# A change to a kernel

A Trainium2 kernel in raw Bass. Each change is traced through the code before it is run; then its result is given, and at the end why.

## The inputs

The reference program's inputs, by name, type and shape:

~~~text
x: float32 [2, 1024, 256]
ctx_1024: float32 [2, 64, 256]
g_xattn: float32 [1]
g_ffn: float32 [1]
L0_xattn_Wq: float32 [256, 16, 64]
L0_xattn_bq: float32 [16, 64]
L0_xattn_Wk: float32 [256, 16, 64]
L0_xattn_bk: float32 [16, 64]
L0_xattn_Wv: float32 [256, 16, 64]
L0_xattn_bv: float32 [16, 64]
L0_xattn_Wo: float32 [16, 64, 256]
L0_xattn_bo: float32 [256]
L0_ffn_W_gate_router: float32 [256, 8]
L0_ffn_expert_bias: float32 [8]
L0_ffn_Wg: float32 [8, 256, 192]
L0_ffn_Wu: float32 [8, 256, 192]
L0_ffn_Wd: float32 [8, 192, 256]
L0_ffn_Wg_s: float32 [256, 192]
L0_ffn_Wu_s: float32 [256, 192]
L0_ffn_Wd_s: float32 [192, 256]
~~~

## The kernel

This version passes the check below. Parts that the changes do not touch are left out, as marked.

~~~python
from contextlib import ExitStack
import concourse.bass as bass
from concourse import mybir
F32 = mybir.dt.float32
F32R = mybir.dt.float32r
I32 = mybir.dt.int32
U32 = mybir.dt.uint32
ALU = mybir.AluOpType
ACT = mybir.ActivationFunctionType
AX_X = mybir.AxisListType.X
P = 128
B, SEQ, D = 2, 1024, 256
KV = 64
H, DH = 16, 64
HP = H // 2
HK = H * KV
KC = D // P
E, F = 8, 192
FH = F // 2
TOKENS = B * SEQ
T = TOKENS // P
TB = SEQ // P
TOPK = 2
SLOT_TILES = (TOKENS * TOPK + E * (P - 1)) // P
Q = SLOT_TILES + 1
RING = 4
TURNS = 2
# ... lines 28 to 35 stand in the diff
ROUTE_EPS = 1e-20
FAR = 8192.0
BIG = 3.0e38
def flamingo_layer(nc, x, ctx_kv, g_xattn, g_ffn, Wq, bq, Wk, bk, Wv, bv, Wo, bo,
                   W_router, expert_bias, Wg, Wu, Wd, Wg_s, Wu_s, Wd_s, out):
    stack = ExitStack()
    with stack:
        def sb(name, shape, dt=F32):
            return stack.enter_context(nc.sbuf_tensor(name, shape, dt))
        def sem(name):
            return stack.enter_context(nc.semaphore(name))
# ... lines 47 to 55 left out
        q_sum = sb("q_sum", [P, HP])
# ... lines 57 to 64 stand in the diff
        gates = sb("gates", [P, 2])
        tgate = sb("tgate", [P, 2])
        half_tgf = sb("half_tgf", [P, 1])
# ... lines 68 to 83 left out
        pT_lo = sb("pT_lo", [P, HP, P], F32R)
# ... lines 85 to 90 left out
        silu_first = sb("silu_first", [P, 1])
        rstd2 = sb("rstd2", [P, 1])
        shift2 = sb("shift2", [P, 1])
        xn2 = sb("xn2", [P, KEEP, ROW])
        xn2T_hi = [sb(f"xn2T_hi{q}", [P, KC, P], F32R) for q in range(2)]
        xn2T_lo = [sb(f"xn2T_lo{q}", [P, KC, P], F32R) for q in range(2)]
        tanh_g = sb("tanh_g", [P, F])
# ... lines 98 to 105 stand in the diff
        upper_f = late_hid[:, 0, 0:P]
        upper = sb("upper", [P, P], F32R)
        ones_r = sb("ones_r", [P, P], F32R)
        before = sb("before", [P, E, E])
# ... lines 110 to 117 left out
        mask = sb("mask", [P, T, E], F32R)
        carry = sb("carry", [P, E], F32R)
# ... lines 120 to 130 left out
        tile_off = sb("tile_off", [1, Q])
# ... lines 132 to 138 stand in the diff
        xg = [probs[:, RING * D + k * ROW:RING * D + (k + 1) * ROW] for k in range(RING - 1)]
        xg.append(pT_hi[:, :, :].rearrange("p c s -> p (c s)")[:, 0:ROW].bitcast(F32))
# ... lines 141 to 154 left out
        raw_ds = fb("raw_ds", [FH, 2, D])
# ... lines 156 to 163 left out
        bank = [stack.enter_context(nc.psum_tensor(f"bank{i}", [P, 512], F32)) for i in range(2, 8)]
        scores_ps = stack.enter_context(nc.psum_tensor("scores_ps", [P, HK], F32))
# ... lines 166 to 168 left out
        rank_at, count_ps = route[:, 0:4 * E], route[:, 32:32 + E]
# ... lines 170 to 172 left out
        lhT_ps = pT_ps
        late_ps = [scores_ps[:, 0:512], scores_ps[:, 512:1024], att_ps]
# ... lines 175 to 178 left out
        rows_dram = nc.dram_tensor("rows_dram", [(PAD_TILE + 1) * P, ROW], F32, kind="Internal").ap()
# ... lines 180 to 190 left out
        const_route = sem("const_route")
# ... lines 192 to 195 left out
        rank_ps_done = sem("rank_ps_done")
# ... lines 197 to 202 stand in the diff
        pads_put = sem("pads_put")
# ... lines 204 to 208 left out
        gathered = [sem(f"gathered{k}") for k in range(RING)]
        scattered = [sem(f"scattered{k}") for k in range(RING)]
# ... lines 211 to 217 left out
        ehT_hi_done = sem("ehT_hi_done")
# ... lines 219 to 225 stand in the diff
        plane1_added = sem("plane1_added")
        late_read = sem("late_read")
# ... lines 228 to 244 left out
        wsh_hi_done = sem("wsh_hi_done")
        wsh_done = sem("wsh_done")
# ... lines 247 to 274 left out
        tanh_done = sem("tanh_done")
# ... lines 276 to 283 stand in the diff
        w_hi_done = sem("w_hi_done")
# ... lines 285 to 287 left out
        GC = HP // NG
        FOLD_JOBS = HP // 2
        B_BANKS = [bank[i] for i in (0, 1, 2, 4, 5)]
# ... lines 291 to 294 left out
        def expert_loop(eng, step):
            turns = (SLOT_TILES - 5 - 2 * RING) // (TURNS * RING)
# ... lines 297 to 315 left out
        def after(eng, s, n):
            if not isinstance(n, int) or n > 0:
                eng.wait_ge(s, n)
        def store(eng, c):
            b, t = c // (TB // 2), 2 * c % TB
            eng.dma_start(out[b, t * P:(t + 2) * P, :].rearrange("(t p) d -> p t d", p=P),
                          x_sb[:, 2 * c:2 * c + 2, :]).then_inc(out_stored, 16)
# ... lines 323 to 335 stand in the diff
            sp.dma_start(ctx_sb[:, :], ctx_kv.rearrange("b s d -> (b s) d")).then_inc(ld_ctx, 16)
# ... lines 337 to 352 left out
            sp.dma_start(raw_sh[:, :, 2 * F:], W_router.rearrange("(k p) e -> p k e", p=P)).then_inc(ld_sh, 16)
# ... lines 354 to 360 stand in the diff
                for half, W in enumerate((Wg, Wu)):
# ... lines 362 to 364 left out
            sp.dma_start(rows_dram[PAD_TILE * P:(PAD_TILE + 1) * P, :], pad_rows[:, :]).then_inc(pads_put, 16)
            for n in range(4):
                if n < 2:
                    sp.wait_ge(w_lo_done, E - 1 + n)
                else:
# ... lines 370 to 376 stand in the diff
            for r in range(KEEP):
                sp.wait_ge(rows_put[r], 16 * TOPK * T // KEEP)
            sp.wait_ge(pads_put, 16 * (E + 1))
            def expert_step(j, k, i):
                n = j + RING
                if k % RING == 0 and in_tiles(n):
                    sp.load(src_regs, tile_src[0:1, bass.ds(n, RING)])
                    sources[:] = [sp.snap(r, min_val=0, max_val=PAD_TILE * P) for r in src_regs]
                if in_tiles(n):
# ... lines 386 to 394 stand in the diff
                sp.wait_ge(scattered[r], 16 * len(range(r, SLOT_TILES, RING)))
            sp.wait_ge(late_added, NB)
# ... lines 397 to 400 left out
        def _(pool):
# ... lines 402 to 407 left out
            nc.gpsimd.affine_select(out=ident[:, :], in_=ident[:, :], compare_op=ALU.not_equal, fill=1.0,
                                    base=0, pattern=[[-1, P]], channel_multiplier=1).then_inc(const_step, 1)
# ... lines 410 to 414 left out
            nc.gpsimd.iota(iota_e[:, :], [[1, E]], base=0, channel_multiplier=0,
                           allow_small_or_imprecise_dtypes=True).then_inc(const_route, 1)
            nc.gpsimd.iota(base_tiles[:, :], [[REGION, E]], base=0, channel_multiplier=0,
                           allow_small_or_imprecise_dtypes=True).then_inc(const_route, 1)
            nc.gpsimd.iota(iota_q[:, :], [[1, Q]], base=0, channel_multiplier=0,
                           allow_small_or_imprecise_dtypes=True).then_inc(const_route, 1)
            nc.gpsimd.memset(xn2[:, :, D:ROW], 0.0).then_inc(pad_ready, 1)
            nc.gpsimd.memset(pad_rows[:, :], 0.0).then_inc(pad_ready, 1)
            pool.wait_ge(pad_ready, 2)
            nc.gpsimd.iota(pair_row[:, :], [[TOPK * P, T]], base=0, channel_multiplier=TOPK,
                           allow_small_or_imprecise_dtypes=True).then_inc(const_route, 1)
# ... lines 426 to 435 stand in the diff
                ts = slice(b * TB, (b + 1) * TB)
                pool.wait_ge(mv1_done, (b + 1) * TB)
                nc.gpsimd.tensor_scalar(ve1[:, ts], mv1[:, ts, 1], LN_EPS, None, ALU.add).then_inc(ln1_step, 1)
# ... lines 439 to 441 left out
                nc.gpsimd.tensor_tensor(shift1[:, ts], mv1[:, ts, 0], rstd1[:, ts], ALU.mult).then_inc(ln1_step, 1)
                pool.wait_ge(ln1_step, 4 * b + 3)
                nc.gpsimd.tensor_scalar(shift1[:, ts], shift1[:, ts], -1.0, 1.0, ALU.mult, ALU.add).then_inc(ln1_step, 1)
# ... lines 445 to 454 left out
            def put_batch(b, part=slice(None)):
                pool.wait_ge(slot_done, b + 1)
                pool.wait_ge(payload_done, b + 1)
                for t in list(range(*BATCHES[b]))[part]:
                    put_rows(t)
# ... lines 460 to 468 left out
            def step(t, q):
# ... lines 470 to 500 left out
                if t == 13:
                    put_batch(2, slice(2, 3))
                if t == 14:
                    put_batch(3, slice(0, 1))
                if t == 15:
# ... lines 506 to 513 stand in the diff
            def expert_step(j, k, i):
                s = j - 2
                ks = (k - 2) % RING
                if in_tiles(s):
                    pool.wait_ge(ycopy_done, s + 1)
                    pool.sem_inc(pool_held, 1)
                    nc.gpsimd.indirect_dma_start(routed_dram[:, :], bass.IndirectOffsetOnAxis(ap=sct_idx[(k - 2) % (2 * RING)][:, 0:1], axis=0),
                                                 y_sb[ks][:, :], None, bounds_check=TOPK * TOKENS - 1,
                                                 oob_is_err=False).then_inc(scattered[ks], 16)
                if isinstance(j, int) and 0 <= j < NB // 2:
# ... lines 524 to 532 stand in the diff
            nc.scalar.activation(tgate[:, :], gates[:, :], ACT.Tanh).then_inc(gates_done, 1)
            act.wait_ge(gates_done, 1)
            nc.scalar.activation(half_tgf[:, :], tgate[:, 1:2], ACT.Copy, scale=0.5).then_inc(gates_done, 1)
            for j in range(HP // 2):
                act.wait_ge(q_beta_done, j + 1)
                for c in (2 * j, 2 * j + 1):
                    nc.scalar.activation(WqT[:, c, :], bank[j][:, (c % 2) * D:(c % 2 + 1) * D], ACT.Identity,
                                         scale=DH ** -0.5, bias=q_beta[:, c:c + 1]).then_inc(wqT_done, 1)
            for kc in range(KC):
                for j in range(FOLD_JOBS):
                    n = kc * FOLD_JOBS + j
                    act.wait_ge(A_ps, n + 1)
                    nc.scalar.activation(fold_cols(A_hi[:, :, kc, :], j), fold_ps(n), ACT.Copy).then_inc(A_hi_done, 1)
            act.wait_ge(ln1_step, 4)
            def B_high(pairs):
                for c in pairs:
                    act.wait_ge(B_ps, c + 1)
                    nc.scalar.activation(B_hi[:, :, c, :], B_BANKS[c % 5][:, :].rearrange("p (b d) -> p b d", b=B),
                                         ACT.Copy, scale=tgate[:, 0:1]).then_inc(B_hi_done, 1)
            def between(t):
# ... lines 553 to 561 stand in the diff
            def gates_of_shared(v):
                act.wait_ge(h_done, v + 1)
                nc.scalar.activation(exp_neg[:, v, :], h_ps[:, 2 * F:2 * F + E], ACT.Exp,
                                     scale=-1.0).then_inc(logit_done, 1)
                after(act, gact_done, v)
                nc.scalar.activation(tanh_g[:, :], h_ps[:, 0:F], ACT.Tanh, scale=0.5).then_inc(tanh_done, 1)
            def second_norm(w):
# ... lines 569 to 571 left out
                nc.scalar.activation(xn2[:, w % KEEP, 0:D], x_sb[:, w, :], ACT.Identity,
                                     scale=rstd2[:, 0:1], bias=shift2[:, 0:1]).then_inc(xn2_done, 1)
            def high_xn2(w, q):
                act.wait_ge(x2T_done, w + 1)
# ... lines 576 to 586 stand in the diff
                scores_first = t < 2
# ... lines 588 to 611 left out
                if inside(n):
                    after(act, xT_done, n - 1)
                    nc.scalar.activation(xn[1 - q][:, :], x_sb[:, n, :], ACT.Identity,
                                         scale=rstd1[:, n:n + 1], bias=shift1[:, n:n + 1]).then_inc(xn_done, 1)
# ... lines 616 to 624 left out
                if 2 + E <= t < 6 + E:
# ... lines 626 to 629 left out
                    nc.scalar.activation(Wd_hi[:, 4 * n:4 * n + 4, :], raw_d[n % 2][:, :, :], ACT.Copy).then_inc(wd_hi_done, 1)
            token_loop(step, between)
            def late_copy(z):
                act.wait_ge(late_done, z + 1)
# ... lines 634 to 654 stand in the diff
                if in_tiles(n):
                    act.wait_ge(gT_done, n + 1)
                    after(act, eh_done, n - 1)
                    nc.scalar.activation(xnT_hi[(k + 1) % 2][:, :, :], gT_ps[(k + 1) % 2][:, 0:D].rearrange("p (k s) -> p k s", k=KC),
                                         ACT.Copy).then_inc(gT_hi_done, 1)
                if in_tiles(j):
                    act.wait_ge(eh_done, j + 1)
                    after(act, ehid_done, j)
                    nc.scalar.activation(gate_act[:, :], eh_ps[k % 2][:, 0:F], ACT.Silu).then_inc(esilu_done, 1)
                if in_tiles(d):
                    act.wait_ge(ehT_done, d + 1)
# ... lines 666 to 675 stand in the diff
        @block.vector
        def _(dve):
            dve.wait_ge(ctxT_ps, 1)
            nc.vector.tensor_copy(ctxT[:, :, :], bank[0][:, 0:KC * P].rearrange("p (k s) -> p k s", k=KC)).then_inc(ctxT_done, 1)
            nc.vector.tensor_scalar(bias_cols[:, 0:HP], bank[0][:, 256:256 + HP], DH ** -0.5 / D, None, ALU.mult).then_inc(ctxT_done, 1)
# ... lines 681 to 713 left out
            def finish_v():
                dve.wait_ge(zeroed, 3)
                for g in range(NG):
                    dve.wait_ge(kv_ps, NG + g + 1)
                    pairs = slice(g * GC, (g + 1) * GC)
                    for p in range(2):
                        rows = slice(64 * p, 64 * p + 64)
                        nc.vector.tensor_tensor(vT[rows, pairs, :, 64 * p:64 * p + 64],
                                                bank[4 + g][rows, :].rearrange("q (c b k) -> q c b k", b=B, k=KV),
                                                bias_cols[rows, 2 * HP + g * GC:2 * HP + (g + 1) * GC].unsqueeze(2).unsqueeze(3)
                                                .to_broadcast([64, GC, B, KV]), ALU.add).then_inc(kv_done, 1)
            def B_low(pairs):
                for c in pairs:
                    dve.wait_ge(B_hi_done, c + 1)
                    nc.vector.scalar_tensor_tensor(out=B_lo[:, :, c, :],
                                                   in0=B_BANKS[c % 5][:, :].rearrange("p (b d) -> p b d", b=B),
                                                   scalar=tgate[:, 0:1], in1=B_hi[:, :, c, :].bitcast(F32),
                                                   op0=ALU.mult, op1=ALU.subtract).then_inc(B_done, 1)
            def shared_low():
# ... lines 733 to 741 stand in the diff
            def chain(ins):
                steps[0] += 1
                ins.then_inc(route_step, 1)
                dve.wait_ge(route_step, steps[0])
            def choose(b):
                a, z = BATCHES[b]
                g = z - a
                part = score_at[:, 0:g * E].rearrange("p (t e) -> p t e", e=E)
                first = e_at[:, 0:g * TOPK].rearrange("p (t k) -> p t k", k=TOPK)
                dve.wait_ge(logit_done, z)
                chain(nc.vector.tensor_scalar(part, exp_neg[:, a:z, :], 1.0, None, ALU.add))
                chain(nc.vector.reciprocal(part, part))
                chain(nc.vector.tensor_tensor(choice[:, 0:g, :], part,
                                              expert_b[:, :].unsqueeze(1).to_broadcast([P, g, E]), ALU.add))
                for t in range(g):
                    largest = nc.vector.max(top[:, t, :], choice[:, t, :])
                chain(largest)
                for t in range(g):
                    index = nc.vector.max_index(top_e[:, t, :], top[:, t, :], choice[:, t, :])
                chain(index)
                nc.vector.tensor_tensor(first[:, :, 0], top_e[:, 0:g, 0], top_e[:, 0:g, 1], ALU.min)
                chain(nc.vector.tensor_tensor(first[:, :, 1], top_e[:, 0:g, 0], top_e[:, 0:g, 1], ALU.max))
                chain(nc.vector.tensor_tensor(hot[:, a:z, :, :], iota_e[:, :].unsqueeze(1).unsqueeze(1).to_broadcast([P, g, TOPK, E]),
                                              first.unsqueeze(3).to_broadcast([P, g, TOPK, E]), ALU.is_equal))
                r = a % KEEP
                n = min(g, KEEP - r)
                after(dve, rows_put[(z - 1) % KEEP], 16 * TOPK * ((z - 1) // KEEP))
                put = nc.vector.tensor_copy(xn2[:, r:r + n, D:D + TOPK], first[:, 0:n, :])
                if n < g:
                    put = nc.vector.tensor_copy(xn2[:, 0:g - n, D:D + TOPK], first[:, n:g, :])
                put.then_inc(payload_done, 1)
                with nc.allow_low_precision(reason="sums of zeros and ones"):
# ... lines 774 to 780 stand in the diff
                g = z - a
                rank = rank_at[:, 0:g * E].rearrange("p (t e) -> p t e", e=E)
                dve.wait_ge(rank_ps_done, b + 1)
                chain(nc.vector.tensor_tensor(hot_val[:, a:z, :, :], hot[:, a:z, :, :],
                                              rank.unsqueeze(2).to_broadcast([P, g, TOPK, E]), ALU.mult))
                with nc.allow_low_precision(reason="row numbers, whole and under 2 ** 15"):
                    nc.vector.tensor_reduce(slot_i[:, a:z, :], hot_val[:, a:z, :, :], AX_X, ALU.add).then_inc(slot_done, 1)
                if last:
                    return
                dve.wait_ge(mask_done, b + 1)
                chain(nc.vector.tensor_reduce(part_ps, mask[:, a:z, :].bitcast(F32).rearrange("p t e -> p e t"), AX_X, ALU.add))
                nc.vector.tensor_tensor(carry[:, :], part_ps, carry[:, :].bitcast(F32), ALU.add).then_inc(carry_done, 1)
                dve.wait_ge(carry_done, b + 2)
            def tables():
                chain(nc.vector.tensor_scalar(count_i[:, :], count_ps, float(P - 1), None, ALU.add))
                chain(nc.vector.tensor_scalar(count_i[:, :], count_i[:, :], P.bit_length() - 1, None, ALU.logical_shift_right))
                chain(nc.vector.tensor_copy(ctiles_ps, count_i[:, :]))
                chain(nc.vector.tensor_tensor(tiles_ps, ctiles_ps, base_tiles[:, :], ALU.subtract))
                chain(nc.vector.tensor_tensor(start_prod[:, :, :], before[:, :, :],
# ... lines 800 to 806 stand in the diff
                chain(nc.vector.tensor_tensor(tile_gap[:, :, :], cmp_ps[0:1, :, :],
                                              gap[0:1, :].unsqueeze(1).to_broadcast([1, Q, E]), ALU.mult))
                chain(nc.vector.tensor_reduce(tile_off[:, :], tile_gap[:, :, :], AX_X, ALU.add))
                chain(nc.vector.tensor_tensor(tile_off[:, :], tile_off[:, :], iota_q[0:1, :], ALU.add))
                nc.vector.tensor_scalar(tile_src[:, :], tile_off[:, :], float(PAD_TILE), float(P), ALU.min,
                                        ALU.mult).then_inc(tile_src_done, 1)
                chain(nc.vector.tensor_reduce(tile_e[:, :], cmp_ps, AX_X, ALU.add))
# ... lines 814 to 819 stand in the diff
                                               op0=ALU.add, op1=ALU.mult).then_inc(gact_done, 1)
                dve.wait_ge(gact_done, v + 1)
                nc.vector.tensor_tensor(late_hid[:, v, :], gate_act[:, :], h_ps[:, F:2 * F], ALU.mult).then_inc(hid_done, 1)
            def low_xn2(w, q):
# ... lines 824 to 835 stand in the diff
                dve.wait_ge(xn_done, t + 1)
                nc.vector.tensor_tensor(x_sb[:, t, :], att_ps[:, 0:D], x_sb[:, t, :], ALU.add).then_inc(x2_done, 1)
                dve.wait_ge(x2_done, t + 1)
                after(dve, mv2_done, t)
# ... lines 840 to 843 left out
            def step(t, q):
# ... lines 845 to 861 left out
                if inside(m):
                    dve.wait_ge(exp_done, m + 1)
                    after(dve, inv_done, m)
                    nc.vector.tensor_reduce(row_sum[:, :], prob[1 - q][:, :].rearrange("p (h k) -> p h k", k=KV),
                                            AX_X, ALU.add).then_inc(sum_done, 1)
                    dve.wait_ge(sum_done, m + 1)
                    after(dve, norm_done, m)
                    nc.vector.reciprocal(row_inv[:, :], row_sum[:, :]).then_inc(inv_done, 1)
                if t == -1:
# ... lines 871 to 876 stand in the diff
                if inside(u):
                    dve.wait_ge(scores_done, u + 1)
                    after(dve, sub_done, u)
# ... lines 880 to 882 left out
                if inside(u):
                    dve.wait_ge(max_done, u + 1)
                    after(dve, pT_done, 2 * t + 2)
                    nc.vector.tensor_tensor(prob[q][:, :].rearrange("p (h k) -> p h k", k=KV), sc,
                                            row_max[:, :].unsqueeze(2).to_broadcast([P, H, KV]),
                                            ALU.subtract).then_inc(sub_done, 1)
                for b, (_, z) in enumerate(BATCHES):
                    if z + 1 == t:
# ... lines 891 to 916 stand in the diff
            def pick():
                chain(nc.vector.tensor_tensor(hot_val[:, :, :, :], hot[:, :, :, :],
                                              score[:, :, :].unsqueeze(2).to_broadcast([P, T, TOPK, E]), ALU.mult))
# ... lines 920 to 927 left out
            def expert_step(j, k, i):
# ... lines 929 to 950 left out
                if in_tiles(c):
                    dve.wait_ge(ey_done, c + 1)
                    after(dve, scattered[kc], 16 * ring_turn(j, k, i, -2))
                    nc.vector.tensor_copy(y_sb[kc][:, :], ey_ps[k % 2][:, 0:D]).then_inc(ycopy_done, 1)
                if in_tiles(d):
                    dve.wait_ge(ehT_hi_done, d + 1)
                    nc.vector.tensor_tensor(hT_lo[:, :, :], ehT_ps[kx][0:FH, 0:2 * P].rearrange("p (k s) -> p k s", k=2),
                                            hT_hi[:, :, :].bitcast(F32), ALU.subtract).then_inc(ehT_lo_done, 1)
            expert_loop(dve, expert_step)
# ... lines 960 to 981 stand in the diff
        def _(pe):
# ... lines 983 to 988 left out
            def project(W_sb, loaded):
                for g in range(NG):
                    pe.wait_ge(*loaded[g])
                    for c in range(g * GC, (g + 1) * GC):
                        for k in range(KC):
                            mm = nc.tensor.matmul(bank[4 + g][:, (c % GC) * P:(c % GC + 1) * P],
# ... lines 995 to 1021 left out
            def fold_v():
                pe.wait_ge(kv_done, 4 * NG)
                for c in range(HP):
                    after(pe, B_done, c - 4)
                    for b in range(B):
# ... lines 1027 to 1029 left out
                        mm = nc.tensor.matmul(B_BANKS[c % 5][:, b * D:(b + 1) * D], vT[:, c, b, :], Wo_sb[:, c, :],
                                              start=(c > 0), stop=True)
                    mm.then_inc(B_ps, 1)
            def between(t):
# ... lines 1034 to 1040 stand in the diff
                nc.tensor.matmul(out_ap, a_hi, b_hi, start=first, stop=False)
                nc.tensor.matmul(out_ap, a_hi, b_lo, start=False, stop=False)
                return nc.tensor.matmul(out_ap, a_lo, b_hi, start=False, stop=last)
            def shared_up(v, q):
                pe.wait_ge(x2T_lo_done, v + 1)
                after(pe, hid_done, v)
                after(pe, logit_done, v)
                for k in range(KC):
                    mm = split_product(h_ps[:, 0:2 * F + E], xn2T_hi[q][:, k, :], xn2T_lo[q][:, k, :],
                                       Wsh_hi[:, k, :], Wsh_lo[:, k, :], k == 0, k == KC - 1)
# ... lines 1051 to 1067 stand in the diff
                pe.wait_ge(mask_done, b + 1)
                pe.wait_ge(carry_done, b + 1)
                nc.tensor.matmul(rank_at[:, 0:g * E], upper[:, :], mask[:, a:z, :].rearrange("p t e -> p (t e)"),
                                 start=True, stop=False, skip_group_check=True)
                for n in range(1, g):
                    nc.tensor.matmul(rank_at[:, n * E:g * E], ones_r[:, :], mask[:, a:z - n, :].rearrange("p t e -> p (t e)"),
                                     start=False, stop=False, skip_group_check=True)
                nc.tensor.matmul(rank_at[:, 0:g * E], ones_r[:, :], carry[:, :].unsqueeze(1).to_broadcast([P, g, E]),
                                 start=False, stop=True, skip_group_check=True).then_inc(rank_ps_done, 1)
            def transpose_xn2(w):
                pe.wait_ge(xn2_done, w + 1)
                pe.wait_ge(xT_lo_done, min(w + 4, T))
                for k in range(KC):
                    mm = nc.tensor.transpose(xT_ps[:, k * P:(k + 1) * P], xn2[:, w % KEEP, k * P:(k + 1) * P], ident[:, :])
# ... lines 1082 to 1092 left out
            def step(t, q):
                u, v, w = t + 2, t - 2, t - 1
                if inside(u):
# ... lines 1096 to 1098 left out
                    for k in range(KC):
                        mm = nc.tensor.transpose(xT_ps[:, k * P:(k + 1) * P], xn[q][:, k * P:(k + 1) * P], ident[:, :])
# ... lines 1101 to 1103 left out
                if inside(t):
                    pe.wait_ge(norm_done, t + 1)
                    for h in range(2):
                        after(pe, pT_lo_done, 2 * t - 1 + h)
                        for c in range(4):
                            mm = nc.tensor.transpose(pT_ps[h][:, c * P:(c + 1) * P],
                                                     prob[q][:, (4 * h + c) * P:(4 * h + c + 1) * P], ident[:, :])
                        mm.then_inc(pT_done, 1)
# ... lines 1112 to 1117 stand in the diff
                    pe.wait_ge(xT_lo_done, u + 1)
                    after(pe, sub_done, u)
                    b = u // TB
                    for half in range(2):
                        cols = slice(half * 512, half * 512 + 512)
                        acc = scores_ps[:, cols]
                        for k in range(KC):
                            mm = split_product(acc, xnT_hi[q][:, k, :], xnT_lo[q][:, k, :],
# ... lines 1126 to 1133 left out
            shared_up(T - 2, T % 2)
            pe.wait_ge(pT_lo_done, 2 * T)
            late_transpose(0)
# ... lines 1137 to 1153 stand in the diff
            late_down(NB - 1)
# ... lines 1155 to 1157 left out
            pe.wait_ge(late_read, NB)
# ... lines 1159 to 1223 left out
~~~

## The check

Each version is built for the chip and then run in the instruction-level simulator with its race detector on. The run must end, and the outputs must be finite and agree with the reference within bounds. A version can fail by a data race, a semaphore race, a deadlock, NaN or inf, wrong values, a read of memory that it has not written, or a refusal by the build. The simulator fills memory that was never written with NaN and refuses most reads of bytes that still belong to an earlier tile.

## Change 1, to the kernel above

~~~diff
--- before.py
+++ after.py
@@ -28,8 +28,10 @@
 ROW = D + 4
 REGION = T + 1
 PAD_TILE = E * REGION
-BATCHES = [(0, 4), (4, 7), (7, 10), (10, 12), (12, 14), (14, 16)]
-NB = 12
+BATCHES = [(0, 4), (4, 7), (7, 10), (10, 12), (12, 14), (14, 15), (15, 16)]
+COUNTED = 3
+PAD_ROWS = T - BATCHES[COUNTED][1] + 1
+NB = 11
 PLANE = 4
 KEEP = 8
 LN_EPS = 1e-5
@@ -57,8 +59,8 @@
         q_beta = sb("q_beta", [P, HP])
         Wsh_hi = sb("Wsh_hi", [P, KC, 2 * F + E], F32R)
         Wsh_lo = sb("Wsh_lo", [P, KC, 2 * F + E], F32R)
-        Wds_hi = sb("Wds_hi", [FH, 2, D], F32R)
-        Wds_lo = sb("Wds_lo", [FH, 2, D], F32R)
+        Wds = sb("Wds", [FH, 2, D])
+        lhT = [sb(f"lhT{q}", [FH, 2, P]) for q in range(2)]
         ident = sb("ident", [P, P])
         bo_row = sb("bo_row", [1, D])
         half_row = sb("half_row", [1, P])
@@ -98,8 +100,7 @@
         gate_act = sb("gate_act", [P, F])
         hid = sb("hid", [P, F])
         late_hid = sb("late_hid", [P, T, F])
-        lhT_hi, lhT_lo = [[pT_lo[0:FH, 4 * q + 2 * n:4 * q + 2 * n + 2, :] for q in range(2)] for n in range(2)]
-        hT_hi, hT_lo = lhT_hi[0], lhT_lo[0]
+        hT_hi, hT_lo = [pT_lo[0:FH, 2 * n:2 * n + 2, :] for n in range(2)]
         iota_e = sb("iota_e", [P, E])
         iota_q = sb("iota_q", [P, Q])
         base_tiles = sb("base_tiles", [P, E])
@@ -132,7 +133,8 @@
         tile_src = sb("tile_src", [1, Q], I32)
         tile_row = sb("tile_row", [1, RING + Q + RING], I32)
         pad_row = sb("pad_row", [1, E], I32)
-        low_tiles = sb("low_tiles", [1, 1], I32)
+        low_turns = sb("low_turns", [1, RING], I32)
+        ring_ahead = sb("ring_ahead", [1, RING])
         pad_rows = sb("pad_rows", [P, ROW])
         sct_idx = [sb(f"sct_idx{k}", [P, 1], I32) for k in range(2 * RING)]
         y_sb = [probs[:, k * D:(k + 1) * D] for k in range(RING)]
@@ -197,6 +199,7 @@
         slot_done = sem("slot_done")
         carry_done = sem("carry_done")
         count_ps_done = sem("count_ps_done")
+        pads_ps_done = sem("pads_ps_done")
         pad_row_done = sem("pad_row_done")
         pad_ready = sem("pad_ready")
         rows_put = [sem(f"rows_put{r}") for r in range(KEEP)]
@@ -219,7 +222,7 @@
         ehT_lo_done = sem("ehT_lo_done")
         ey_done = sem("ey_done")
         ycopy_done = sem("ycopy_done")
-        low_tiles_done = sem("low_tiles_done")
+        low_turns_done = sem("low_turns_done")
         plane0_loaded = [sem(f"plane0_loaded{c}") for c in range(T // PLANE)]
         plane1_loaded = [sem(f"plane1_loaded{c}") for c in range(CHUNKS)]
         plane0_added = sem("plane0_added")
@@ -276,8 +279,7 @@
         gact_done = sem("gact_done")
         hid_done = sem("hid_done")
         lhT_ps_done = sem("lhT_ps_done")
-        lhT_hi_done = sem("lhT_hi_done")
-        lhT_lo_done = sem("lhT_lo_done")
+        lhT_done = sem("lhT_done")
         late_done = sem("late_done")
         late_added = sem("late_added")
         raw_loaded = [sem("raw_loaded0"), sem("raw_loaded1")]
@@ -323,13 +325,14 @@
         def load_plane(eng, k, t, n, loaded):
             rows = routed_dram[t * TOPK * P:(t + n) * TOPK * P, :].rearrange("(t p k) d -> p t k d", p=P, k=TOPK)
             eng.dma_start(plane[k][:, t:t + n, :], rows[:, :, k, :]).then_inc(loaded, 16)
-        def put_pads(eng, part):
-            regs = [eng.alloc_register(f"pad{r}") for r in range(E // 2)]
+        def put_pads(eng):
+            regs = [eng.alloc_register(f"pad{r}") for r in range(E)]
             eng.wait_ge(pad_row_done, 1)
-            eng.load(regs, pad_row[0:1, part * E // 2:(part + 1) * E // 2])
+            eng.load(regs, pad_row[0:1, :])
             for r in regs:
-                at = eng.snap(r, min_val=0, max_val=(PAD_TILE - 1) * P)
-                eng.dma_start(rows_dram[bass.ds(at, P), :], pad_rows[:, :]).then_inc(pads_put, 16)
+                at = eng.snap(r, min_val=0, max_val=(PAD_TILE - PAD_ROWS) * P)
+                eng.dma_start(rows_dram[bass.ds(at, PAD_ROWS * P), :].rearrange("(p r) d -> p r d", r=PAD_ROWS),
+                              pad_rows[:, :].unsqueeze(1).to_broadcast([P, PAD_ROWS, ROW])).then_inc(pads_put, 16)
         block = stack.enter_context(nc.Block())
         @block.sync
         def _(sp):
@@ -354,7 +357,8 @@
             sp.dma_start(raw_ds[:, :, :], Wd_s.rearrange("(k p) d -> p k d", p=FH)).then_inc(ld_sh, 16)
             sp.dma_start(x_sb[:, TB:T, :], x[1].rearrange("(t p) d -> p t d", p=P)).then_inc(ld_x[1], 16)
             sp.wait_ge(B_done, HP)
-            sp.wait_ge(wsh_done, 2)
+            sp.wait_ge(wsh_done, 1)
+            sp.wait_ge(wsh_hi_done, 2)
             for e in range(E):
                 q = e % 2
                 after(sp, w_lo_done, e - 1)
@@ -370,7 +374,7 @@
                     sp.wait_ge(wd_lo_done, n - 1)
                 sp.dma_start(raw_d[n % 2][:, :, :],
                              Wd[2 * n:2 * n + 2].rearrange("e (k p) d -> p (e k) d", p=FH)).then_inc(ld_d[n % 2], 16)
-            put_pads(sp, 0)
+            put_pads(sp)
             src_regs = [sp.alloc_register(f"src{r}") for r in range(RING)]
             sources = []
             sp.wait_ge(tile_src_done, 1)
@@ -386,9 +390,11 @@
                     after(sp, sct_idx_done, j + 1)
                     sp.dma_start(xg[k % RING][:, :], rows_dram[bass.ds(sources[k % RING], P), :]).then_inc(gathered[k % RING], 16)
             expert_loop(sp, expert_step)
-            sp.wait_ge(low_tiles_done, 1)
-            low_rows = sp.value_load(low_tiles[0:1, 0:1], min_val=TOKENS // P + RING, max_val=SLOT_TILES + RING)
-            sp.wait_ge(ycopy_done, low_rows)
+            sp.wait_ge(low_turns_done, 1)
+            turns = [sp.value_load(low_turns[0:1, r:r + 1], min_val=16 * (TOKENS // P // RING), max_val=16 * (SLOT_TILES // RING + 1))
+                     for r in range(RING)]
+            for r in range(RING):
+                sp.wait_ge(scattered[r], turns[r])
             for c in range(T // PLANE):
                 load_plane(sp, 0, c * PLANE, PLANE, plane0_loaded[c])
             for r in range(RING):
@@ -426,10 +432,12 @@
             nc.gpsimd.memset(pad_rows[:, D + TOPK:D + TOPK + 1], FAR).then_inc(pad_ready, 1)
             nc.gpsimd.iota(before[:, :, :], [[-1, E], [1, E]], base=0, channel_multiplier=0,
                            allow_small_or_imprecise_dtypes=True).then_inc(const_route, 1)
+            nc.gpsimd.iota(ring_ahead[:, :], [[-1, RING]], base=RING - 1, channel_multiplier=0,
+                           allow_small_or_imprecise_dtypes=True).then_inc(const_route, 1)
             nc.gpsimd.memset(tile_row[:, :], 0).then_inc(const_route, 1)
             nc.gpsimd.memset(ones_r[:, :].bitcast(F32), 1.0).then_inc(const_route, 1)
             nc.gpsimd.memset(upper_f, 1.0).then_inc(const_route, 1)
-            pool.wait_ge(const_route, 8)
+            pool.wait_ge(const_route, 9)
             nc.gpsimd.affine_select(out=upper_f, in_=upper_f, compare_op=ALU.is_gt, fill=0.0,
                                     base=0, pattern=[[1, P]], channel_multiplier=-1).then_inc(const_route, 1)
             def norm_factors(b):
@@ -506,8 +514,10 @@
                     put_batch(3, slice(1, 2))
             token_loop(step, between)
             second_norm(T - 1)
+            pool.wait_ge(pads_put, 16 * (E + 1))
             put_batch(4)
             put_batch(5)
+            put_batch(6)
             def late_add(z):
                 pool.wait_ge(late_read, z + 1)
                 nc.gpsimd.tensor_tensor(x_sb[:, z, :], late_out[:, z, :], x_sb[:, z, :], ALU.add).then_inc(late_added, 1)
@@ -524,9 +534,6 @@
                     late_add(2 * j)
                     late_add(2 * j + 1)
             expert_loop(pool, expert_step)
-            for s in range(SLOT_TILES - RING, SLOT_TILES):
-                pool.wait_ge(scattered[s % RING], 16 * (s // RING + 1))
-                pool.sem_inc(ycopy_done, 1)
         @block.scalar
         def _(act):
             act.wait_ge(ld_misc, 64)
@@ -553,9 +560,9 @@
                 if t == -2:
                     act.wait_ge(ld_sh, 64)
                     nc.scalar.activation(Wsh_hi[:, :, :], raw_sh[:, :, :], ACT.Copy).then_inc(wsh_hi_done, 1)
-                    nc.scalar.activation(Wds_hi[:, :, :], raw_ds[:, :, :], ACT.Copy, scale=half_tgf[0:FH, 0:1]).then_inc(wsh_hi_done, 1)
+                    nc.scalar.activation(Wds[:, :, :], raw_ds[:, :, :], ACT.Copy, scale=half_tgf[0:FH, 0:1]).then_inc(wsh_hi_done, 1)
                 if t == 0:
-                    act.wait_ge(const_route, 9)
+                    act.wait_ge(const_route, 10)
                     nc.scalar.activation(upper[:, :], upper_f, ACT.Copy).then_inc(upper_done, 1)
                 if t == 3:
                     act.wait_ge(ln1_step, 8)
@@ -576,11 +583,11 @@
                 after(act, h_done, w - 1)
                 nc.scalar.activation(xn2T_hi[q][:, :, :], xT_ps[:, 0:D].rearrange("p (k s) -> p k s", k=KC),
                                      ACT.Copy).then_inc(x2T_hi_done, 1)
-            def late_high(z):
+            def late_hidden(z):
                 act.wait_ge(lhT_ps_done, z + 1)
                 after(act, late_done, z - 1)
-                nc.scalar.activation(lhT_hi[z % 2][:, :, :], lhT_ps[z % 2][0:FH, 0:2 * P].rearrange("p (k s) -> p k s", k=2),
-                                     ACT.Copy).then_inc(lhT_hi_done, 1)
+                nc.scalar.activation(lhT[z % 2][:, :, :], lhT_ps[z % 2][0:FH, 0:2 * P].rearrange("p (k s) -> p k s", k=2),
+                                     ACT.Copy).then_inc(lhT_done, 1)
             def step(t, q):
                 u, v, m, w, n = t + 2, t - 2, t + 1, t - 1, t + 3
                 folding = t == -1
@@ -634,21 +641,15 @@
                 nc.scalar.activation(late_out[:, z, :], late_ps[z % 3][:, 0:D], ACT.Copy).then_inc(late_read, 1)
             gates_of_shared(T - 2)
             second_norm(T - 1)
-            late_high(0)
+            late_hidden(0)
             high_xn2(T - 1, (T - 1) % 2)
-            late_high(1)
-            late_high(2)
+            late_hidden(1)
             late_copy(0)
             gates_of_shared(T - 1)
-            late_high(3)
-            late_copy(1)
-            late_high(4)
-            late_copy(2)
-            put_pads(act, 1)
-            for z in range(5, NB):
-                late_high(z)
-                late_copy(z - 2)
-            late_copy(NB - 2)
+            nc.scalar.activation(silu_first[:, :], half_tgf[:, :], ACT.Silu)
+            for z in range(2, NB):
+                late_hidden(z)
+                late_copy(z - 1)
             late_copy(NB - 1)
             def expert_step(j, k, i):
                 n, d = j + 1, j - 1
@@ -666,10 +667,9 @@
                     after(act, ey_done, d)
                     nc.scalar.activation(hT_hi[:, :, :], ehT_ps[(k + 1) % 2][0:FH, 0:2 * P].rearrange("p (k s) -> p k s", k=2),
                                          ACT.Copy).then_inc(ehT_hi_done, 1)
-            nc.scalar.activation(silu_first[:, :], half_tgf[:, :], ACT.Silu)
             expert_loop(act, expert_step)
             for z in range(NB, T):
-                late_high(z)
+                late_hidden(z)
             for c in range(T // 2):
                 act.wait_ge(plane1_added, 2 * (c + 1))
                 store(act, c)
@@ -733,9 +733,6 @@
                 dve.wait_ge(wsh_hi_done, 1)
                 nc.vector.tensor_tensor(Wsh_lo[:, :, :], raw_sh[:, :, :], Wsh_hi[:, :, :].bitcast(F32),
                                         ALU.subtract).then_inc(wsh_done, 1)
-                dve.wait_ge(wsh_hi_done, 2)
-                nc.vector.scalar_tensor_tensor(out=Wds_lo[:, :, :], in0=raw_ds[:, :, :], scalar=half_tgf[0:FH, 0:1],
-                                               in1=Wds_hi[:, :, :].bitcast(F32), op0=ALU.mult, op1=ALU.subtract).then_inc(wsh_done, 1)
             dve.wait_ge(gates_done, 2)
             dve.wait_ge(const_step, 5)
             steps = [0]
@@ -774,7 +771,7 @@
                     nc.vector.tensor_reduce(mask[:, a:z, :], hot[:, a:z, :, :].rearrange("p t k e -> p t e k"),
                                             AX_X, ALU.add).then_inc(mask_done, 1)
             def pad_rows_at():
-                dve.wait_ge(count_ps_done, 1)
+                dve.wait_ge(pads_ps_done, 1)
                 nc.vector.tensor_copy(pad_row[:, :], count_ps[0:1, :]).then_inc(pad_row_done, 1)
             def place(b, last=False):
                 a, z = BATCHES[b]
@@ -800,7 +797,6 @@
                                               tiles_ps.unsqueeze(1).to_broadcast([P, E, E]), ALU.mult))
                 chain(nc.vector.tensor_reduce(start_f[:, :], start_prod[:, :, :], AX_X, ALU.add))
                 chain(nc.vector.tensor_tensor(end_ps, tiles_ps, start_f[:, :], ALU.add))
-                nc.vector.tensor_scalar(low_tiles[:, :], start_f[0:1, E - 1:E], float(RING), None, ALU.add).then_inc(low_tiles_done, 1)
                 nc.vector.tensor_scalar(gap[:, :], tiles_ps, -1.0, float(REGION), ALU.mult, ALU.add)
                 chain(nc.vector.tensor_tensor(cmp_ps, iota_q[:, :].unsqueeze(2).to_broadcast([P, Q, E]),
                                               end_ps.unsqueeze(1).to_broadcast([P, Q, E]), ALU.is_ge))
@@ -814,6 +810,9 @@
                 chain(nc.vector.tensor_scalar(tile_e[:, :], tile_e[:, :], float(E - 1), None, ALU.min))
                 nc.vector.tensor_scalar(tile_row[:, RING:RING + Q], tile_e[0:1, :], float(KC), None,
                                         ALU.mult).then_inc(tile_row_done, 1)
+                chain(nc.vector.tensor_scalar(low_turns[:, :], ring_ahead[:, :], start_f[0:1, E - 1:E], None, ALU.add))
+                nc.vector.tensor_scalar(low_turns[:, :], low_turns[:, :], RING.bit_length() - 1, 4, ALU.logical_shift_right,
+                                        ALU.logical_shift_left).then_inc(low_turns_done, 1)
             def hidden(v):
                 dve.wait_ge(tanh_done, v + 1)
                 nc.vector.scalar_tensor_tensor(out=gate_act[:, :], in0=tanh_g[:, :], scalar=1.0, in1=h_ps[:, 0:F],
@@ -824,12 +823,9 @@
                 dve.wait_ge(x2T_hi_done, w + 1)
                 nc.vector.tensor_tensor(xn2T_lo[q][:, :, :], xT_ps[:, 0:D].rearrange("p (k s) -> p k s", k=KC),
                                         xn2T_hi[q][:, :, :].bitcast(F32), ALU.subtract).then_inc(x2T_lo_done, 1)
-            def late_low(z):
-                dve.wait_ge(lhT_hi_done, z + 1)
-                nc.vector.tensor_tensor(lhT_lo[z % 2][:, :, :], lhT_ps[z % 2][0:FH, 0:2 * P].rearrange("p (k s) -> p k s", k=2),
-                                        lhT_hi[z % 2][:, :, :].bitcast(F32), ALU.subtract).then_inc(lhT_lo_done, 1)
             def late_add(z):
                 dve.wait_ge(late_done, z + 1)
+                dve.wait_ge(plane0_added, z + 1)
                 nc.vector.tensor_tensor(x_sb[:, z, :], late_ps[z % 3][:, 0:D], x_sb[:, z, :], ALU.add).then_inc(late_read, 1)
             def second_norm(t):
                 dve.wait_ge(att_done, t + 1)
@@ -871,6 +867,8 @@
                     B_low(range(HP // 2, HP))
                 for b, (_, z) in enumerate(BATCHES):
                     if z + 2 == t:
+                        if b == COUNTED:
+                            pad_rows_at()
                         place(b)
                 if inside(v):
                     hidden(v)
@@ -891,26 +889,22 @@
                         choose(b)
                 if inside(t):
                     second_norm(t)
-            dve.wait_ge(const_route, 9)
+            dve.wait_ge(const_route, 10)
             dve.wait_ge(ld_misc, 64)
             chain(nc.vector.tensor_scalar(before[:, :, :], before[:, :, :], 0.0, None, ALU.is_lt))
             nc.vector.tensor_copy(carry[:, :], base_tiles[:, :]).then_inc(carry_done, 1)
             dve.wait_ge(carry_done, 1)
             token_loop(step)
             place(4)
+            choose(5)
             hidden(T - 2)
-            late_low(0)
             low_xn2(T - 1, (T - 1) % 2)
-            late_low(1)
-            late_low(2)
-            choose(5)
-            late_low(3)
-            pad_rows_at()
-            place(5, last=True)
+            place(5)
+            choose(6)
+            dve.wait_ge(count_ps_done, 1)
+            place(6, last=True)
             tables()
             hidden(T - 1)
-            for z in range(4, NB):
-                late_low(z)
             def scores_again():
                 chain(nc.vector.tensor_scalar(score[:, :, :], exp_neg[:, :, :], 1.0, None, ALU.add))
                 chain(nc.vector.reciprocal(score[:, :, :], score[:, :, :]))
@@ -960,22 +954,19 @@
             def add_low(c):
                 dve.wait_ge(plane0_loaded[c], 16)
                 for t in range(c * PLANE, (c + 1) * PLANE):
-                    dve.wait_ge(late_read, max(T - RING, t + 1))
                     nc.vector.scalar_tensor_tensor(out=x_sb[:, t, :], in0=plane[0][:, t, :], scalar=weight[:, t, 0:1],
                                                    in1=x_sb[:, t, :], op0=ALU.mult, op1=ALU.add).then_inc(plane0_added, 1)
             dve.wait_ge(late_added, NB)
+            for c in range(T // PLANE):
+                add_low(c)
             for z in range(NB, T):
-                late_low(z)
-                if z < NB + T // PLANE - 1:
-                    add_low(z - NB)
-                if z > NB:
-                    late_add(z - 1)
-            late_add(T - 1)
-            add_low(T // PLANE - 1)
+                late_add(z)
             for c in range(CHUNKS):
                 dve.wait_ge(plane1_loaded[c], 16)
                 for t in (2 * c, 2 * c + 1):
                     dve.wait_ge(plane0_added, t + 1)
+                    if t >= NB:
+                        dve.wait_ge(late_read, t + 1)
                     nc.vector.scalar_tensor_tensor(out=x_sb[:, t, :], in0=plane[1][:, t, :], scalar=weight[:, t, 1:2],
                                                    in1=x_sb[:, t, :], op0=ALU.mult, op1=ALU.add).then_inc(plane1_added, 1)
         @block.tensor
@@ -1034,7 +1025,8 @@
                 if t == 0:
                     pe.wait_ge(B_done, HP)
                 if t == 2:
-                    pe.wait_ge(wsh_done, 2)
+                    pe.wait_ge(wsh_done, 1)
+                    pe.wait_ge(wsh_hi_done, 2)
                 if t == 2:
                     pe.wait_ge(upper_done, 1)
             def split_product(out_ap, a_hi, a_lo, b_hi, b_lo, first, last):
@@ -1051,17 +1043,21 @@
                 mm.then_inc(h_done, 1)
             def late_transpose(z):
                 pe.wait_ge(hid_done, z + 1)
-                after(pe, lhT_lo_done, z - 1)
+                after(pe, lhT_done, z - 1)
                 for k in range(2):
                     mm = nc.tensor.transpose(lhT_ps[z % 2][0:FH, k * P:(k + 1) * P], late_hid[:, z, k * FH:(k + 1) * FH], ident[:, :])
                 mm.then_inc(lhT_ps_done, 1)
             def late_down(z):
-                pe.wait_ge(lhT_lo_done, z + 1)
+                pe.wait_ge(lhT_done, z + 1)
                 after(pe, late_read, z - 2)
                 for k in range(2):
-                    mm = split_product(late_ps[z % 3][:, 0:D], lhT_hi[z % 2][:, k, :], lhT_lo[z % 2][:, k, :],
-                                       Wds_hi[:, k, :], Wds_lo[:, k, :], k == 0, k == 1)
+                    mm = nc.tensor.matmul(late_ps[z % 3][:, 0:D], lhT[z % 2][:, k, :], Wds[:, k, :], start=(k == 0), stop=(k == 1))
                 mm.then_inc(late_done, 1)
+            def count(tiles, done):
+                mm = nc.tensor.matmul(count_ps, ones_r[:, :], carry[:, :], start=True, stop=False)
+                for t in tiles:
+                    mm = nc.tensor.matmul(count_ps, ones_r[:, :], mask[:, t, :], start=False, stop=t == tiles[-1])
+                mm.then_inc(done, 1)
             def rank(b):
                 a, z = BATCHES[b]
                 g = z - a
@@ -1112,6 +1108,8 @@
                 for b, (_, z) in enumerate(BATCHES):
                     if z + 2 == t:
                         rank(b)
+                        if b == COUNTED:
+                            count(range(*BATCHES[b]), pads_ps_done)
                 if inside(v):
                     shared_up(v, q)
                 if inside(u):
@@ -1137,17 +1135,15 @@
             late_transpose(1)
             transpose_xn2(T - 1)
             late_down(0)
+            rank(5)
+            shared_up(T - 1, (T - 1) % 2)
             late_transpose(2)
-            shared_up(T - 1, (T - 1) % 2)
             late_down(1)
             pe.wait_ge(x2_done, T)
             late_transpose(3)
             late_down(2)
-            rank(5)
-            nc.tensor.matmul(count_ps, ones_r[:, :], carry[:, :], start=True, stop=False)
-            for t in range(*BATCHES[5]):
-                mm = nc.tensor.matmul(count_ps, ones_r[:, :], mask[:, t, :], start=False, stop=t == T - 1)
-            mm.then_inc(count_ps_done, 1)
+            rank(6)
+            count(range(*BATCHES[6]), count_ps_done)
             for z in range(4, NB):
                 late_transpose(z)
                 late_down(z - 1)
~~~

### Trace

1. Inventory in diff order.
   - Constants: seven `BATCHES`, `COUNTED = 3`, `PAD_ROWS = 16 - 12 + 1 = 5`, `NB` 12 to 11.
   - Buffers: `Wds_hi/lo` become fp32 `Wds`; new `lhT[2]`, `low_turns`, `ring_ahead`; `hT_hi/lo` are resliced from `pT_lo`.
   - Semaphores: `pads_ps_done`, `low_turns_done` and `lhT_done` are new; `lhT_hi_done`, `lhT_lo_done` and `low_tiles_done` go.
   - SP: `put_pads` handles all 8 experts, 5 tiles each; `wsh` waits change; four waits on `scattered` replace the `ycopy_done` wait.
   - Pool: one more `const_route` increment, a `pads_put` wait, `put_batch(6)`; the tail of `sem_inc(ycopy_done, 1)` is removed.
   - ACT: `late_hidden` replaces `late_high`, the order of late work changes, and the Silu warm-up moves.
   - DVE: `Wds_lo`, `late_low` and `low_tiles` go; `low_turns` is added; pads are counted at batch 3; the tail is reordered.
   - PE: a single matmul per k in `late_down`, a `count` helper, and ranks 5 and 6.

2. Do the early pads stay in their regions and cover the tails? After tile 11 an expert has at most 12*128 rows. Its start is at most (7*17 + 12)*128 = 131*128, and `(PAD_TILE - PAD_ROWS) * P` is (136 - 5)*128, the same. Five tiles end at tile 17 of a region of 17. The last four tiles add at most 512 rows and rounding 127, which is below 640. The later real rows overwrite pads, so order matters: Pool runs `pool.wait_ge(pads_put, 16 * (E + 1))` before `put_batch(4)`, that is 144 from nine DMAs, all of them. Batches 0 to 3 lie below the pad start. The repeated read of `pad_rows` is a source, and a source may repeat by the Trainium skill's DMA page. Closed.

3. Can that wait form a cycle? SP needs `pad_row_done`, from `pad_rows_at()` at t = 14, which needs `pads_ps_done` from PE at t = 14. Neither waits for `put_batch(4)`. `choose(5)` needs `rows_put[6]` at 32 and `choose(6)` needs `rows_put[7]` at 32, both from the puts of tiles 6 and 7. No cycle here.

4. Does `count` collide with the rank read in the `route` bank? At t = 14 PE issues `rank(3)` and then `count`. DVE waits `pads_ps_done` in `pad_rows_at()` before `place(3)`, so the count has finished before either read. `rank(4)` waits `carry_done` 5, which `place(3)` gives after both reads. In `count`, `start=True` clears written bits and not data, as the skill's PSUM page states, so the rank values remain. For batch 6, `dve.wait_ge(count_ps_done, 1)` stands before `place(6)`. The bank is guarded.

5. Carry numbers at the tail: the initial copy makes 1 and `place(b)` makes b + 2. `rank(5)` waits 6, met by `place(4)`; `rank(6)` waits 7, met by `place(5)`. `choose(6)` needs `logit_done` 16, from `gates_of_shared(15)`, from `shared_up(15)`, which PE issues before `late_transpose(2)`. It needs `hid_done` 15, from `hidden(14)`, which DVE runs before `place(5)`. The order is satisfiable.

6. `const_route` increments: iota_e, base_tiles, iota_q, pair_row, before, ring_ahead, tile_row, ones_r, upper_f make 9, and the affine select makes 10. The waits at 9 and 10 agree.

7. `low_turns`: `ring_ahead` is 3, 2, 1, 0. For S tiles before expert 7, ring r has (S + 3 - r) >> 2 scatters, shifted left 4. S = 16 gives 64 for each ring, the stated minimum. S = 39 gives 160, 160, 160, 144, and the maximum is 16*(9 + 1) = 160. The second `tensor_scalar` uses int32 in and out with two bit operations. Is a partial count from a second DMA possible on one `scattered[r]`? DVE waits for the previous scatter of `kc` before `ycopy_done`, so one is in flight at a time. Rows of plane 0 belong to the smaller expert index, hence experts 0 to 6. Values and waits agree. What `plane[0]` aliases is in left-out lines.

8. Late path buffers. ACT writes `lhT[z % 2]` after `late_done` z - 1, which covers the reader z - 2. PE overwrites `lhT_ps[z % 2]` after `lhT_done` z - 1, covering the copy of z - 2. `late_down(z)` waits `late_read` z - 2, covering z - 3 in `late_ps[z % 3]`. Both operands of the new matmul are fp32 in SBUF at partitions 0 to 95. ACT writes `Wds` from `raw_ds`, and PE waits `wsh_hi_done` 2. These close. ACT copies are `late_copy(0)`, then 1 to 9 inside the loop, then `late_copy(10)`: 11, so `pe.wait_ge(late_read, NB)` is met.

9. Who adds these 11 tiles? Pool's `late_add(z)` is the only printed increment of `late_added`. It is called under `if isinstance(j, int) and 0 <= j < NB // 2:` with `late_add(2 * j)` and `late_add(2 * j + 1)`. In the passing code `NB // 2` = 6, so j = 0 to 5 handles z = 0 to 11, 12 increments, equal to NB. Now `NB // 2` = 5: j = 0 gives z 0 and 1; j = 2 gives 4 and 5; the last, j = 4, gives 8 and 9. The total is 10. Is z = 10 handled between the definition and the expert step, or after the loop? The definition is followed directly by `def expert_step`, and `expert_loop(pool, expert_step)` is now followed by `@block.scalar`. There is no such call. The DVE function named `late_add` runs for z = 11 to 15 and increments `late_read`, not `late_added`.

10. Consequence: DVE reaches `dve.wait_ge(late_added, NB)`, wants 11 and finds 10 for ever. SP reaches `sp.wait_ge(late_added, NB)` with the same shortage. No `add_low` runs, `plane0_added` stays at 0, and ACT's `after(...)`-free wait on `plane1_added` before `store` never passes. Could a left-out line supply the eleventh? Pool alone supplied exactly 12 before, and no printed line suggests another source.

11. Weighing: batches, pads, carry, turns and late buffers close on the printed lines. Register use on SP grows, but the Trainium skill does not say what the builder's limit is. The odd `NB` against pairs of two is certain on every schedule and blocks both SP and DVE before any output is finished. The forecast is a hang, with 10 increments against a wait for 11.

Verdict before the run: it deadlocks (chance of passing: 4 in 100).

### Result

The version deadlocked.

~~~text
DeadlockException: Deadlock detected!
simulate(): machine quiescent with 13 timeline(s) still parked — deadlock:
  The program has branches, so an instruction said to be still to come may never run.
  Core 0: SP is stuck at I-448 (DMACopy, kernel.py:327): late_added (Sem228) is 10 and must be >= 11. Everything found on this core that adds to it has run; PL I-876 (TensorTensor, kernel.py:523) is the last in program order.
  Core 0: DVE is stuck at I-3014 (EventSemaphore, just before kernel.py:957): late_added (Sem228) is 10 and must be >= 11. Everything found on this core that adds to it has run; PL I-876 (TensorTensor, kernel.py:523) is the last in program order.
  Core 0: PL is stuck at I-6026 (EventSemaphore, just after kernel.py:530): barrier_Pool_Activation_PE_DVE_SP_gather (Sem96) is 0 and must be >= 4. PE I-6019 (Drain, just after kernel.py:1054) would add 1, but comes 6 instructions after I-6006, where PE is stuck; 3 more instructions would add to it.
  Core 0: PE is stuck at I-6006 (Matmult, kernel.py:1054): late_read (Sem174) is 11 and must be >= 12. DVE I-3036 (TensorTensor, kernel.py:829) would add 1, but comes 18 instructions after I-3014, where DVE is stuck; 4 more instructions would add to it.
  Core 0: ACT is stuck at I-1747 (DMACopy, kernel.py:323): plane1_added (Sem173) is 0 and must be >= 2. DVE I-3051 (TensorScalarPtr, kernel.py:970) would add 1, but comes 28 instructions after I-3014, where DVE is stuck; 15 more instructions would add to it.
~~~

## Trying a fix

Step 9 found this fault. SP and DVE both report `late_added` at 10 against 11, and the last adder named, PL I-876 at line 523, is Pool's paired call. A repair has to supply z = 10 once, without z = 11, which DVE adds.

~~~diff
--- before.py
+++ after.py
@@ -531,7 +531,7 @@
                                                  y_sb[ks][:, :], None, bounds_check=TOPK * TOKENS - 1,
                                                  oob_is_err=False).then_inc(scattered[ks], 16)
-                if isinstance(j, int) and 0 <= j < NB // 2:
-                    late_add(2 * j)
-                    late_add(2 * j + 1)
+                if isinstance(j, int) and 0 <= j < (NB + 1) // 2:
+                    for z in range(2 * j, min(2 * j + 2, NB)):
+                        late_add(z)
             expert_loop(pool, expert_step)
         @block.scalar
~~~

Now j = 5 adds only z = 10, so Pool gives 11 increments. The passing kernel used j = 5 too, and ACT's eleventh `late_copy` precedes its expert loop, so no cycle arises. SP and DVE then move on, which frees PE and ACT. The risk is the newly reached tail: the plane additions, DVE's five late additions, left-out aliases of `plane[1]`, and the first comparison of values. The printed waits there close, so a pass is likely. Chance of passing: 83 in 100.

The patched version passed the check.

The run confirms that the missing addition of z = 10 was the fault and that the tail behind it closes in the simulator; the patched version was not run on a chip. The patch cures the fault and gives up neither an overlap nor a part of the change. One reading is loose: line 523 is the `tensor_tensor` inside `late_add`, which the paired calls reach.

## Why change 1 failed

The deciding rule, from code and message, is that a wait needs as many increments as it asks for. Before the change the even `NB` protected these lines: division by two lost nothing, so calls in pairs covered every tile that the waits counted. A chip would hang too: no instruction supplies the eleventh increment.

The trace in hindsight. The forecast of a hang was right, and step 9 decided it. Step 10 also named the stalls of DVE, SP and ACT; the stall of PE at `late_read` was not traced but follows from DVE's, since DVE never reaches its own late additions. Its doubt about a further increment in left-out lines is settled by the message, which finds nothing more to come. The pass of the patched version bears out the early pads, the carry order, `low_turns` and the late buffers in the simulator only. Step 7 left the memory behind `plane[0]` to left-out lines, and step 11 left the register limit open; the build and that pass raise no objection to either.

To carry over. When a tile count changes, recount every loop that derives its trips from it by integer division, and compare its increments with the waits that use the undivided count, above all when an even count becomes odd.
